# A change to a kernel

A Trainium2 kernel in raw Bass. Each change is traced through the code before it is run; then its result is given, and at the end why.

## The inputs

From the reference program:

~~~python
kernel_name = 'mk_seq_postln_d1_jaxref_r8_28b925'
_drawn_inputs = setup_inputs
def setup_inputs(seed: int=0):
    np.random.seed(seed)
    _w = jnp.asarray
    def _L0_attn_setup():
        import math
        import jax, jax.numpy as jnp
        import numpy as np
        B, T, C, H = (8, 128, 128, 16)
        HD = C // H
        key = jax.random.key(seed)
        ks = jax.random.split(key, 7)
        return {'x': jax.random.normal(ks[0], (B, T, C), dtype=jnp.float32), 'Wattn': jax.random.normal(ks[1], (C, 3 * C), dtype=jnp.float32) * 0.02, 'battn': jax.random.normal(ks[2], (3 * C,), dtype=jnp.float32) * 0.02, 'Wproj': jax.random.normal(ks[3], (C, C), dtype=jnp.float32) * 0.02, 'bproj': jax.random.normal(ks[4], (C,), dtype=jnp.float32) * 0.02, 'embk': jax.random.normal(ks[5], (T, HD), dtype=jnp.float32) * 0.02, 'embv': jax.random.normal(ks[6], (T, HD), dtype=jnp.float32) * 0.02}
    _L0_attn_in = _L0_attn_setup()
    def _L0_ffn_setup():
        import jax, jax.numpy as jnp
        import numpy as np
        B, S, H, I, E_ROUTED, TOP_K = (8, 256, 128, 256, 8, 2)
        def _expert(x, Wg, Wu, Wd):
            return jax.nn.silu(x @ Wg.T) * (x @ Wu.T) @ Wd.T
        key = jax.random.key(seed)
        ks = jax.random.split(key, 9)
        s = 0.02
        return {'x': jax.random.normal(ks[0], (B, S, H), dtype=jnp.float32), 'Wg_s': jax.random.normal(ks[1], (I, H), dtype=jnp.float32) * s, 'Wu_s': jax.random.normal(ks[2], (I, H), dtype=jnp.float32) * s, 'Wd_s': jax.random.normal(ks[3], (H, I), dtype=jnp.float32) * s, 'Wg': jax.random.normal(ks[4], (E_ROUTED, I, H), dtype=jnp.float32) * s, 'Wu': jax.random.normal(ks[5], (E_ROUTED, I, H), dtype=jnp.float32) * s, 'Wd': jax.random.normal(ks[6], (E_ROUTED, H, I), dtype=jnp.float32) * s, 'Wr': jax.random.normal(ks[7], (E_ROUTED, H), dtype=jnp.float32) * s, 'rb': jnp.zeros((E_ROUTED,), dtype=jnp.float32)}
    _L0_ffn_in = _L0_ffn_setup()
    _d = {'L0_attn_x': _L0_attn_in['x'], 'L0_attn_Wattn': _L0_attn_in['Wattn'], 'L0_attn_battn': _L0_attn_in['battn'], 'L0_attn_Wproj': _L0_attn_in['Wproj'], 'L0_attn_bproj': _L0_attn_in['bproj'], 'L0_attn_embk': _L0_attn_in['embk'], 'L0_attn_embv': _L0_attn_in['embv'], 'L0_ffn_Wg_s': _L0_ffn_in['Wg_s'], 'L0_ffn_Wu_s': _L0_ffn_in['Wu_s'], 'L0_ffn_Wd_s': _L0_ffn_in['Wd_s'], 'L0_ffn_Wg': _L0_ffn_in['Wg'], 'L0_ffn_Wu': _L0_ffn_in['Wu'], 'L0_ffn_Wd': _L0_ffn_in['Wd'], 'L0_ffn_Wr': _L0_ffn_in['Wr'], 'L0_ffn_rb': _L0_ffn_in['rb']}
    _x0 = _d['L0_attn_x']
    _d['L0_attn_x'] = jax.random.normal(jax.random.fold_in(jax.random.key(seed), 1), (16, 256, 128), dtype=_x0.dtype)
    del _x0
    return _d
def setup_inputs(seed=0):
    import zlib
    import numpy as np
    out = dict(_drawn_inputs(seed))
    spreads = {'L0_ffn_rb': (0.0, 0.8)}
    factors = {'L0_attn_Wattn': 7.242,
     'L0_attn_battn': 8.0,
     'L0_attn_Wproj': 6.179,
     'L0_attn_bproj': 2.747,
     'L0_attn_embk': 8.0,
     'L0_attn_embv': 8.0,
     'L0_ffn_Wg_s': 6.703,
     'L0_ffn_Wu_s': 6.509,
     'L0_ffn_Wd_s': 6.449,
     'L0_ffn_Wg': 8.0,
     'L0_ffn_Wu': 8.0,
     'L0_ffn_Wd': 8.0,
     'L0_ffn_Wr': 8.0}
    for name, (base, spread) in spreads.items():
        noise = np.random.default_rng([zlib.crc32(name.encode()), seed]).standard_normal(out[name].shape)
        drawn = base * np.exp(spread * noise) if base else spread * noise
        out[name] = jnp.asarray(drawn.astype(out[name].dtype))
    for name, factor in factors.items():
        out[name] = (out[name] * factor).astype(out[name].dtype)
    return out
~~~

## The kernel

This version passes the check below. Parts that the changes do not touch are left out, as marked.

~~~python
# ... lines 1 to 4 stand in the diff
ACT = mybir.ActivationFunctionType
AX = mybir.AxisListType
F32 = mybir.dt.float32
F16 = mybir.dt.float16
BF16 = mybir.dt.bfloat16
P = 128
EPS = 1e-5
def attention_and_experts(nc, x, xT, Wqkv, bqk, bv, Wp, bp, ekrows, evrows, Wup, Wdn, WrT, rb,
                          ident_in, m8_in, mh_in, sel8_in, causal_in, tri_in, out):
    B, T, C = x.shape
    H = 16
    D = C // H
    REL = T - P
    G = T // 8
    PAIRS = G // 2
    SCALE = 1.0 / float(D) ** 0.5
    E1 = Wup.shape[2]
    E = E1 - 1
    I = Wup.shape[3]
    TILES = B * T // P
    assert C == P and T == 2 * P and D == 8 and I == 2 * P and REL == P
    outer = ExitStack()
    with outer:
        def sem(name):
            return outer.enter_context(nc.semaphore(name))
        def keep(name, shape, dt):
            return outer.enter_context(nc.sbuf_tensor(name, shape, dt))
        R = keep("R", [P, TILES, C], F32)
        xTh = keep("xTh", [P, TILES * P], F16)
        xTl = keep("xTl", [P, TILES * P], F16)
        wuph = keep("wuph", [P, 2, E1, I], F16)
        wupl = keep("wupl", [P, 2, E1, I], F16)
        wrh = keep("wrh", [P, E], F16)
        wrl = keep("wrl", [P, E], F16)
# ... lines 39 to 44 stand in the diff
        att = ExitStack()
        with att:
            def sb(name, shape, dt):
                return att.enter_context(nc.sbuf_tensor(name, shape, dt))
# ... lines 49 to 55 stand in the diff
            bp_bc = sb("bp_bc", [P, C], F32)
            m8 = sb("m8", [P, P], F16)
            mh = sb("mh", [P, P], F16)
# ... lines 59 to 62 left out
            ekh = sb("ekh", [P, ESW], F16)
            ekl = sb("ekl", [P, ESW], F16)
            evw = sb("evw", [P, 2, 16, 8, D], F32)
            xTb = [sb(f"xTb{i}", [P, T], F32) for i in range(2)]
            xb = sb("xb", [P, 2, C], F32)
            qs = sb("qs", [P, 2, T], F16)
            qbd = [sb(f"qbd{i}", [P, 2, G, P], F16) for i in range(2)]
            q2rep = sb("q2rep", [P, H, T], F16)
            q2 = [sb(f"q2_{i}", [P, G, P], F16) for i in range(2)]
            kf = sb("kf", [P, T], F32)
            khi = [sb(f"khi{i}", [P, T], F16) for i in range(2)]
            klo = [sb(f"klo{i}", [P, T], F16) for i in range(2)]
            v1 = [sb(f"v1_{i}", [P, 2, H, 32], F32) for i in range(2)]
            nmax = sb("nmax", [P, G], F32)
            WB = [P * (g // (G // 2) + 1) for g in range(G)]
            PB = [sum(WB[:g]) for g in range(G)]
            prob = sb("prob", [P, sum(WB)], F32)
# ... lines 80 to 103 stand in the diff
            ek_ready = sem("ek_ready")
            bks_ready = sem("bks_ready")
            xT_in = [sem("xT_in0"), sem("xT_in1")]
            xb_in = sem("xb_in")
            qk_ready = sem("qk_ready")
            hi_done = sem("hi_done")
# ... lines 110 to 121 left out
            tr_ready = sem("tr_ready")
            tr_out_a = sem("tr_out_a")
            tr_out_v = sem("tr_out_v")
# ... lines 125 to 131 stand in the diff
            qbdl_done = sem("qbdl_done")
            st_done = sem("st_done")
            ln_chain = sem("ln_chain")
# ... lines 135 to 143 left out
            ORDER = [15, 14, 13, 12, 11, 10, 1, 0, 9, 8, 3, 2, 7, 6, 5, 4]
            assert sorted(ORDER) == list(range(PAIRS))
            def bank(o, par):
# ... lines 147 to 158 left out
            Y_SPILLS = 4 + 16
# ... lines 160 to 171 left out
            block = att.enter_context(nc.Block())
            @block.sync
            def _(sp):
# ... lines 175 to 183 left out
                def spread_q(m, par):
# ... lines 185 to 187 left out
                    for a in range(2):
                        src = qd[par][a].rearrange("d h t -> d (h t)")
# ... lines 190 to 197 left out
                def spill_y2(n, par, half, rs):
                    if half == 0:
                        y_out_wait(sp, n, Y_ACT[-1])
                        y_out_wait(sp, n, Y_DVE[-1])
                    for r in rs:
                        row, tt = 64 * half + D * r, 7 - r
                        at = P * half + 16 * tt
                        sp.dma_start(y2d[par].rearrange("h d t -> d h t")[:, :, at:at + 16],
                                     z2[row:row + D, :, tt, :]).then_inc(y_spill, 16)
                def back_y(n, par):
                    sp.wait_ge(y_spill, (n + 1) * (16 * Y_SPILLS))
                    sp.wait_ge(yT_done, n + 1)
                    for dst, src in ((yT1, y1d[par][:, 0:D, :]), (den, y1d[par][:, D:2 * D, :]), (yT2, y2d[par])):
                        sp.dma_start(dst[:, :], src).then_inc(y_back, 16)
# ... lines 212 to 231 left out
                sp.dma_start(wqkv[:, :], Wqkv).then_inc(early_in, 16)
                sp.dma_start(bqk_col[:, :], bqk).then_inc(early_in, 16)
                sp.dma_start(bv_bc[:, :], bv.partition_broadcast(P)).then_inc(early_in, 16)
                for dst, src in ((mh, mh_in), (m8, m8_in), (ek32, ekrows), (sel8, sel8_in), (causal, causal_in),
                                 (ident, ident_in)):
                    sp.dma_start(dst[:, :], src).then_inc(const_in, 16)
                spill_q(0, 0)
                spread_q(0, 0)
                step(0, 0, first=True)
                with sp.Fori(0, B // 2 - 1, 1) as i:
# ... lines 242 to 250 stand in the diff
                pool.dma_start(bp_bc[:, :], bp.partition_broadcast(P)).then_inc(late_in, 16)
                pool.wait_ge(q2rep_in, 32)
                pool.dma_start(evw[:, :, :, :, :].rearrange("p b j r d -> p (b j r d)"), evrows).then_inc(late_in, 16)
                pool.dma_start(wp[:, :], Wp).then_inc(late_in, 16)
                pool.dma_start(wup32, Wup[:, 0, :, :]).then_inc(wup_in, 16)
                pool.dma_start(wr32[:, :], WrT).then_inc(moe_weights_in, 16)
                pool.dma_start(rb_bc[:, :], rb.partition_broadcast(P)).then_inc(moe_weights_in, 16)
                pool.dma_start(tri[:, :, :].rearrange("p a b -> p (a b)"), tri_in).then_inc(moe_weights_in, 16)
# ... lines 259 to 267 left out
                def residual(n):
                    pool.wait_ge(xb_in, n * 16 + 16)
                    pool.wait_ge(r_done, n + 1)
                    nc.gpsimd.tensor_tensor(xpb[:, :, :], xb[:, :, :], bp_bc[:, :].unsqueeze(1).broadcast_to([P, 2, C]),
                                            ALU.add).then_inc(xpb_done, 1)
# ... lines 273 to 297 left out
            def _(pe):
# ... lines 299 to 310 left out
                def project_out(n, m):
                    pe.wait_ge(yT_done, n + 2)
                    pe.wait_ge(v_done, m)
                    pe.wait_ge(xl_done, n + 1)
                    nc.tensor.matmul(XB[:, 0:C], yT[:, 0:P], wp[:, :], start=True, stop=True)
                    nc.tensor.matmul(XB[:, C:2 * C], yT[:, P:T], wp[:, :], start=True,
                                     stop=True).then_inc(proj_ready, 1)
                def turn_rows(n):
                    pe.wait_ge(x1_done, n + 1)
                    for i in range(2):
                        last = nc.tensor.transpose(XB[:, P * i:P * i + P], rt[:, i, :], ident[:, :])
                    last.then_inc(xturn_ready, 1)
# ... lines 323 to 355 left out
                def content(n, par, k, blk):
# ... lines 357 to 360 left out
                    src = (pt1 if blk else pt0)[:, :].rearrange("p (g h t) -> p g h t", h=H, t=8)
                    for jj in range(2):
                        for hq in range(4):
                            h = 4 * (2 * k + jj) + hq
                            o = bank(k, par)[32 * hq:32 * hq + 32, T * jj + P * blk:T * jj + T]
                            last = nc.tensor.matmul(o, v1[par][:, blk, h, :], src[:, :, h, :],
                                                    start=(jj == 0 and blk == 1), stop=(blk == 0),
                                                    skip_group_check=True, tile_position=(0, 32 * hq))
                    if blk == 0:
                        last.then_inc(y_ready, 1)
                def relative(n, par, loads):
# ... lines 372 to 375 left out
                    for k in loads:
                        if k >= 4:
                            y_out_wait(pe, n, k - 4)
                        for jj in range(4):
                            j = 4 * (k - 2) + jj
                            for half, blk in ((0, 0), (1, 0), (1, 1)):
                                lhs = evw[:, 1 - (half - blk), 15 - j, :, :].rearrange("p r d -> p (r d)")
                                src = p1[:, :, j // 8, :, j % 8] if blk else p0[:, half, :, j // 8, :, j % 8]
                                last = nc.tensor.matmul(bank(k, par)[64 * half:64 * half + 64, P * jj:P * jj + P], lhs, src,
                                                        start=(jj == 0 and blk == 0), stop=(half == blk),
                                                        skip_group_check=True, tile_position=(0, 64 * half))
                        last.then_inc(y_ready, 1)
                def step(n, par, halfm, first=False, last=False):
# ... lines 389 to 410 left out
                    if not first:
                        turn_rows(n - 1)
# ... lines 413 to 418 left out
                step(0, 0, 0, first=True)
                with pe.Fori(0, B // 2 - 1, 1) as i:
# ... lines 421 to 428 stand in the diff
                    act.wait_ge(qk_ready, m + 1)
                    if not (isinstance(m, int) and m == 0):
# ... lines 431 to 433 left out
                    nc.scalar.activation(khi[par][:, :], XB[:, T:2 * T], ACT.Identity, bias=bks_col[:, 0:1],
                                         scale=SCALE).then_inc(hi_done, 1)
# ... lines 436 to 444 left out
                def turned(n, k):
                    g0, blk = GROUPS[k]
                    act.wait_ge(tr_ready, n * NG + k + 1)
                    dst = pt1[:, P * (g0 - G // 2):P * (g0 - G // 2) + 512] if blk else pt0[:, P * g0:P * g0 + 512]
                    nc.scalar.activation(dst, TB[k % 3][:, :], ACT.Copy).then_inc(tr_out_a, 1)
                def step(n, par, first=False, last=False):
# ... lines 451 to 460 left out
                    for k in Y_ACT:
# ... lines 462 to 464 left out
                        else:
                            j0 = 4 * (k - 2)
                            nc.scalar.activation(z2[:, :, :, j0:j0 + 4].rearrange("p h t j -> p j t h"),
                                                 bank(k, par)[:, :].rearrange("p (j t h) -> p j t h", j=4, t=8),
                                                 ACT.Copy).then_inc(y_out_a, 1)
                    if not first:
                        rows_hi(n - 1)
                def rows_hi(n):
                    act.wait_ge(xturn_ready, n + 1)
                    nc.scalar.activation(xTh[:, bass.ds(n * T, T)], XB[:, 0:T], ACT.Copy).then_inc(xh_done, 1)
# ... lines 475 to 478 left out
                step(0, 0, first=True)
                with act.Fori(0, B // 2 - 1, 1) as i:
# ... lines 481 to 487 stand in the diff
                    dve.wait_ge(hi_done, m + 1)
                    if not (isinstance(m, int) and m == 0):
                        dve.wait_ge(qbdl_done, m)
                    nc.vector.scalar_tensor_tensor(out=qs[:, 1, :], in0=XB[:, 0:T], scalar=bqk_col[:, 0:1],
                                                   in1=qs[:, 0, :], op0=ALU.add, op1=ALU.subtract).then_inc(qlo_done, 1)
                    if not (isinstance(m, int) and m == 0):
                        dve.wait_ge(klo_done, m)
                    nc.vector.tensor_scalar(kf[:, :], XB[:, T:2 * T], bqk_col[:, 1:2], SCALE, ALU.add,
                                            ALU.mult).then_inc(kf_done, 1)
# ... lines 497 to 528 left out
                def turned(n, k):
                    g0, blk = GROUPS[k]
                    dve.wait_ge(tr_ready, n * NG + k + 1)
                    dst = pt1[:, P * (g0 - G // 2):P * (g0 - G // 2) + 512] if blk else pt0[:, P * g0:P * g0 + 512]
                    nc.vector.tensor_copy(dst, TB[k % 3][:, :]).then_inc(tr_out_v, 1)
                def invert(n, half):
                    dve.wait_ge(y_back, n * 48 + 48)
                    nc.vector.reciprocal(rden[:, P * half:P * half + P], den[:, P * half:P * half + P]).then_inc(rden_done, 1)
                def normalise(n):
                    nc.vector.tensor_tensor(ysum[:, :], yT1[:, :], yT2[:, :], ALU.add).then_inc(ysum_done, 1)
                    dve.wait_ge(ysum_done, n + 1)
                    dve.wait_ge(rden_done, n * 2 + 2)
                    nc.vector.tensor_tensor(yT[:, :], ysum[:, :], rden[:, :], ALU.mult).then_inc(yT_done, 1)
                def residual(n):
                    dve.wait_ge(proj_ready, n + 1)
                    dve.wait_ge(xpb_done, n + 1)
                    nc.vector.tensor_tensor(rt[:, :, :], XB[:, 0:2 * C].rearrange("p (i c) -> p i c", i=2),
# ... lines 546 to 552 stand in the diff
                    last.then_inc(x1_done, 1)
                def keep_rows(n):
                    dve.wait_ge(x1_done, n + 1)
                    dve.wait_ge(w_split, 4)
                    nc.vector.tensor_copy(R[:, bass.ds(n * 2, 2), :], rt[:, :, :]).then_inc(st_done, 1)
                def rows_lo(n):
                    dve.wait_ge(xh_done, n + 1)
                    nc.vector.tensor_tensor(xTl[:, bass.ds(n * T, T)], XB[:, 0:T], xTh[:, bass.ds(n * T, T)],
                                            ALU.subtract).then_inc(xl_done, 1)
# ... lines 562 to 611 left out
                nc.vector.tensor_tensor(qbd[0][:, 1, :, :].rearrange("p g (h t) -> p g h t", h=H),
                                        qs[:, 1, :].rearrange("p (g t) -> p g t", t=8).unsqueeze(2)
                                        .broadcast_to([P, G, H, 8]),
                                        mh[:, :].rearrange("p (h t) -> p h t", h=H).unsqueeze(1)
                                        .broadcast_to([P, G, H, 8]), ALU.mult).then_inc(qbdl_done, 1)
                nc.vector.tensor_copy(ekh[:, :], ek32[:, :]).then_inc(ek_ready, 1)
                dve.wait_ge(ek_ready, 1)
                nc.vector.tensor_tensor(ekl[0:64, :], ek32[0:64, :], ekh[0:64, :], ALU.subtract).then_inc(ek_ready, 1)
                for p in range(PIECES):
                    mask_q2(0, 0, p)
                step(0, 0, first=True)
                with dve.Fori(0, B // 2 - 1, 1) as i:
# ... lines 624 to 672 stand in the diff
            return ctx.enter_context(nc.sbuf_tensor(name, shape, dt))
        def ps(name):
# ... lines 675 to 719 stand in the diff
                    sp.dma_start(o[:, bass.ds((i * 2 + par) * CH, CH), :], acc[par][:, :, :]).then_inc(stored[par], 16)
            sp.wait_ge(stored[0], 16 * (NCH // 2))
# ... lines 722 to 853 stand in the diff
    import ml_dtypes
    import numpy as np
    import concourse.bacc as bacc
    from concourse.bass_utils import run_bass_kernel_spmd
    f = lambda a: np.ascontiguousarray(np.asarray(a))
    x = f(L0_attn_x)
    B, T, C = x.shape
    E = L0_ffn_Wr.shape[0]
    bqkv = f(L0_attn_battn)
    last = L0_attn_embk.shape[0] - 1
# ... lines 864 to 879 left out
    tri = np.broadcast_to(np.tril(np.ones((E, E), np.float32), -1).reshape(1, -1), (128, E * E))
# ... lines 881 to 895 left out
~~~

## The check

Each version is built for the chip and then run in the instruction-level simulator with its race detector on. The run must end, and the outputs must be finite and agree with the reference within bounds. A version can fail by a data race, a semaphore race, a deadlock, NaN or inf, wrong values, a read of memory that it has not written, or a refusal by the build. The simulator fills memory that was never written with NaN and refuses most reads of bytes that still belong to an earlier tile. The race detector takes semaphore waits and drains, with what follows from them, as order. Queue order serves between TensorE's matmuls and transposes, except in the row-tile case below; on another engine it does not order a compute instruction's write after an earlier compute instruction's read, whatever the distance. It also counts as data races, when nothing orders them, two engines on one PSUM bank and 32-partition quadrant, reads included; two matmuls from different row tiles of one tiling mode into one bank and quadrant; and two Pool instructions in which different Q7 cores both read or both write the same 16 partitions, the cores being counted from each operand's start partition. A wait on an engine's compute instruction covers its earlier compute instructions. Most reads of SBUF or PSUM bytes last written under another tensor's name are refused, padding included.

## Change 1, to the kernel above

~~~diff
--- before.py
+++ after.py
@@ -1,4 +1,5 @@
 from contextlib import ExitStack
+from types import SimpleNamespace
 import concourse.bass as bass
 from concourse import mybir
 ALU = mybir.AluOpType
@@ -39,6 +40,22 @@
         rb_bc = keep("rb_bc", [P, E], F32)
         ident = keep("ident", [P, P], F32)
         tri = keep("tri", [P, E, E], F32)
+        z2 = keep("z2", [P, H, 8, 16], F32)
+        yT1 = keep("yT1", [P, T], F32)
+        yT2 = keep("yT2", [P, T], F32)
+        den = keep("den", [P, T], F32)
+        ysum = keep("ysum", [P, T], F32)
+        rden = keep("rden", [P, T], F32)
+        yT = keep("yT", [P, T], F32)
+        xpb = keep("xpb", [P, 2, C], F32)
+        rt = keep("rt", [P, 2, C], F32)
+        lnst = keep("lnst", [P, 2, 6], F32)
+        lnmv = keep("lnmv", [P, 2, 2], F32)
+        lntmp = keep("lntmp", [P, 4, 2], F32)
+        wp = keep("wp", [P, C], F32)
+        y1d = [nc.dram_tensor(f"y1d{i}", [H, 2 * D, T], F32, kind="Internal").ap() for i in range(2)]
+        y2d = [nc.dram_tensor(f"y2d{i}", [H, D, T], F32, kind="Internal").ap() for i in range(2)]
+        y_spill = sem("y_spill")
         moe_weights_in = sem("moe_weights_in")
         w_split = sem("w_split")
         const_in = sem("const_in")
@@ -49,7 +66,6 @@
             wup32 = R[:, TILES - E1 * I // C:TILES, :].rearrange("p (e k) c -> p e (k c)", e=E1)
             wr32 = sb("wr32", [P, E], F32)
             wqkv = sb("wqkv", [P, 3 * C], F32)
-            wp = sb("wp", [P, C], F32)
             bqk_col = sb("bqk_col", [P, 2], F32)
             bks_col = sb("bks_col", [P, 1], F32)
             bv_bc = sb("bv_bc", [P, C], F32)
@@ -80,24 +96,10 @@
             pt0 = sb("pt0", [P, G * P], F32)
             pt1 = sb("pt1", [P, G * P // 2], F32)
             z1 = sb("z1", [P, H // 4, T], F32)
-            z2 = sb("z2", [P, H, 8, 16], F32)
-            yT1 = sb("yT1", [P, T], F32)
-            yT2 = sb("yT2", [P, T], F32)
-            den = sb("den", [P, T], F32)
-            ysum = sb("ysum", [P, T], F32)
-            rden = sb("rden", [P, T], F32)
-            yT = sb("yT", [P, T], F32)
-            xpb = sb("xpb", [P, 2, C], F32)
-            rt = sb("rt", [P, 2, C], F32)
-            lnst = sb("lnst", [P, 2, 6], F32)
-            lnmv = sb("lnmv", [P, 2, 2], F32)
-            lntmp = sb("lntmp", [P, 4, 2], F32)
             S = [att.enter_context(nc.psum_tensor(f"S{i}", [P, 512], F32)) for i in range(4)]
             TB = [att.enter_context(nc.psum_tensor(f"TB{i}", [P, 512], F32)) for i in range(3)]
             XB = att.enter_context(nc.psum_tensor("XB", [P, 512], F32))
             qd = [nc.dram_tensor(f"qd{i}", [2, D, H, T], F16, kind="Internal").ap() for i in range(2)]
-            y1d = [nc.dram_tensor(f"y1d{i}", [H, 2 * D, T], F32, kind="Internal").ap() for i in range(2)]
-            y2d = [nc.dram_tensor(f"y2d{i}", [H, D, T], F32, kind="Internal").ap() for i in range(2)]
             early_in = sem("early_in")
             late_in = sem("late_in")
             zeroed = sem("zeroed")
@@ -125,7 +127,6 @@
             y_ready = sem("y_ready")
             y_out_a = sem("y_out_a")
             y_out_v = sem("y_out_v")
-            y_spill = sem("y_spill")
             y_back = sem("y_back")
             ysum_done = sem("ysum_done")
             rden_done = sem("rden_done")
@@ -242,9 +243,6 @@
                     step(i * 2 + 1, 1)
                     step(i * 2 + 2, 0)
                 step(B - 1, 1, last=True)
-                spill_y2(B - 1, 1, 0, range(8))
-                spill_y2(B - 1, 1, 1, range(8))
-                back_y(B - 1, 1)
             @block.gpsimd
             def _(pool):
                 nc.gpsimd.memset(prob[:, :], 0.0).then_inc(zeroed, 1)
@@ -421,8 +419,6 @@
                     step(i * 2 + 1, 1, i + 1)
                     step(i * 2 + 2, 0, i + 1)
                 step(B - 1, 1, 0, last=True)
-                project_out(B - 1, B)
-                turn_rows(B - 1)
             @block.scalar
             def _(act):
                 def split_hi(m, par):
@@ -481,7 +477,6 @@
                     step(i * 2 + 1, 1)
                     step(i * 2 + 2, 0)
                 step(B - 1, 1, last=True)
-                rows_hi(B - 1)
             @block.vector
             def _(dve):
                 def split_lo(m, par):
@@ -546,7 +541,8 @@
                                             xpb[:, :, :], ALU.add).then_inc(r_done, 1)
                 def layer_norm(n):
                     dve.wait_ge(r_done, n + 2)
-                    normalise_rows(nc, dve, ln_chain, n * LN_STEPS(2), rt, 2, lnst, lnmv, lntmp)
+                    for stage in range(LN_STAGES):
+                        normalise_rows(nc, dve, ln_chain, n * LN_STEPS(2), rt, 2, lnst, lnmv, lntmp, stage)
                     for i in range(2):
                         last = nc.vector.tensor_scalar(rt[:, i, :], rt[:, i, :], lnmv[:, i, 0:1], lntmp[:, 1, i:i + 1],
                                                        ALU.subtract, ALU.mult)
@@ -624,49 +620,49 @@
                     step(i * 2 + 1, 1)
                     step(i * 2 + 2, 0)
                 step(B - 1, 1, last=True)
-                invert(B - 1, 0)
-                invert(B - 1, 1)
-                normalise(B - 1)
-                residual(B - 1)
-                layer_norm(B - 1)
-                keep_rows(B - 1)
-                rows_lo(B - 1)
-        experts(nc, sem, E, E1, I, TILES, R, xTh, xTl, wuph, wupl, Wdn, wrh, wrl, rb_bc, tri, out)
+        last = SimpleNamespace(y_spill=y_spill, y_spilled=16 * (Y_SPILLS * (B - 1) + 4), y1d=y1d[1], y2d=y2d[1], z2=z2,
+                               yT1=yT1, yT2=yT2, den=den, ysum=ysum, rden=rden, yT=yT, wp=wp, xpb=xpb, rt=rt, lnst=lnst,
+                               lnmv=lnmv, lntmp=lntmp, ident=ident, T=T)
+        experts(nc, sem, last, E, E1, I, TILES, R, xTh, xTl, wuph, wupl, Wdn, wrh, wrl, rb_bc, tri, out)
 CONSTS = 16 * 6
 LATE = 16 * 3
 ZEROS = 1 + 3
+LN_STAGES = 4
 def LN_STEPS(rows):
     return 2 * rows + 12
-def normalise_rows(nc, dve, chain, base, src, rows, st, mv, tmp):
-    done = [0]
+def normalise_rows(nc, dve, chain, base, src, rows, st, mv, tmp, stage):
+    done = [0 if stage == 0 else 2 * rows + 3 * stage]
     def link(ins):
         done[0] += 1
         ins.then_inc(chain, 1)
     def linked(ins):
         link(ins)
         dve.wait_ge(chain, base + done[0])
-    for i in range(rows):
-        link(nc.vector.bn_stats(st[:, i, :], src[:, i, :]))
-    dve.wait_ge(chain, base + done[0])
-    nc.vector.memset(tmp[:, 3, 0:1], 0.0)
-    for i in range(rows):
-        link(nc.vector.bn_aggr(mv[:, i, :], st[:, i, :]))
-    dve.wait_ge(chain, base + done[0])
     ve, r, t = tmp[:, 0, 0:rows], tmp[:, 1, 0:rows], tmp[:, 2, 0:rows]
-    I32 = mybir.dt.int32
-    linked(nc.vector.tensor_scalar(ve, mv[:, :, 1], EPS, None, ALU.add))
-    linked(nc.vector.tensor_scalar(t.bitcast(I32), ve.bitcast(I32), 1, None, ALU.logical_shift_right))
-    linked(nc.vector.tensor_scalar(r.bitcast(I32), t.bitcast(I32), -1.0, float(0x5f3759df), ALU.mult, ALU.add))
-    for _ in range(3):
+    if stage == 0:
+        for i in range(rows):
+            link(nc.vector.bn_stats(st[:, i, :], src[:, i, :]))
+        dve.wait_ge(chain, base + done[0])
+        nc.vector.memset(tmp[:, 3, 0:1], 0.0)
+        for i in range(rows):
+            link(nc.vector.bn_aggr(mv[:, i, :], st[:, i, :]))
+        dve.wait_ge(chain, base + done[0])
+        I32 = mybir.dt.int32
+        linked(nc.vector.tensor_scalar(ve, mv[:, :, 1], EPS, None, ALU.add))
+        linked(nc.vector.tensor_scalar(t.bitcast(I32), ve.bitcast(I32), 1, None, ALU.logical_shift_right))
+        linked(nc.vector.tensor_scalar(r.bitcast(I32), t.bitcast(I32), -1.0, float(0x5f3759df), ALU.mult, ALU.add))
+        assert done[0] == 2 * rows + 3
+    else:
         linked(nc.vector.scalar_tensor_tensor(out=t, in0=r, scalar=-0.5, in1=r, op0=ALU.mult, op1=ALU.mult))
         linked(nc.vector.tensor_tensor(t, t, ve, ALU.mult))
         linked(nc.vector.scalar_tensor_tensor(out=r, in0=t, scalar=1.5, in1=r, op0=ALU.add, op1=ALU.mult))
-    assert done[0] == LN_STEPS(rows)
-def experts(nc, sem, E, E1, I, TILES, R, xTh, xTl, wuph, wupl, Wdn, wrh, wrl, rb_bc, tri, out):
+def experts(nc, sem, last, E, E1, I, TILES, R, xTh, xTl, wuph, wupl, Wdn, wrh, wrl, rb_bc, tri, out):
     C = P
     CH = 4
     NCH = TILES // CH
     TOK = CH * P
+    T = last.T
+    NL = TILES - T // P
     ctx = ExitStack()
     with ctx:
         def sb(name, shape, dt):
@@ -675,45 +671,79 @@
             return ctx.enter_context(nc.psum_tensor(name, [P, 512], F32))
         acc = [sb(f"acc{i}", [P, CH, C], F32) for i in range(2)]
         wdn32 = sb("wdn32", [P, E1, 2, C], F32)
+        wdnh = sb("wdnh", [P, E1, 2, C], F16)
+        wdnl = sb("wdnl", [P, E1, 2, C], F16)
         lnst = sb("lnst2", [P, CH, 6], F32)
         lnmv = sb("lnmv2", [P, CH, 2], F32)
         lntmp = sb("lntmp2", [P, 4, CH], F32)
         logit = sb("logit", [P, TILES, E], F32)
         pr = sb("pr", [P, TILES, E], F32)
-        gt = sb("gt", [P, TILES, E, E], F32)
-        eq = sb("eq", [P, TILES, E, E], F32)
-        rank = sb("rank", [P, TILES, E], F32)
-        cw = sb("cw", [P, TILES, E1], F32)
+        prc = sb("prc", [P, CH, E], F32)
+        gt = sb("gt", [P, CH, E, E], F32)
+        eq = sb("eq", [P, CH, E, E], F32)
+        rank = sb("rank", [P, CH, E], F32)
         cwc = [sb(f"cwc{i}", [P, CH, E1], F32) for i in range(2)]
         sg = [sb(f"sg{i}", [P, TOK], F32) for i in range(3)]
-        hid = [sb(f"hid{i}", [P, TOK], F32) for i in range(6)]
-        GB = [ps(f"GB{i}") for i in range(3)]
+        hid = [sb(f"hid{i}", [P, TOK], F32) for i in range(3)]
+        hidh = [sb(f"hidh{i}", [P, TOK], F16) for i in range(6)]
+        hidl = [sb(f"hidl{i}", [P, TOK], F16) for i in range(6)]
+        GB = [ps(f"GB{i}") for i in range(2)]
         UB = [ps(f"UB{i}") for i in range(3)]
         DB = [ps(f"DB{i}") for i in range(2)]
+        MX = ps("MX")
+        LG = MX[:, T:T + TILES * E]
         wdn_in = sem("wdn_in")
+        wdnh_done = sem("wdnh_done")
+        wdnl_done = sem("wdnl_done")
         logit_ready = sem("logit_ready")
         logit_done = sem("logit_done")
         pr_done = sem("pr_done")
-        rank_steps = sem("rank_steps")
-        cw_done = sem("cw_done")
-        cwc_done = sem("cwc_done")
+        rank_chain = sem("rank_chain")
+        ones_done = sem("ones_done")
         acc_in = sem("acc_in")
         up_ready = sem("up_ready")
         silu_done = sem("silu_done")
         hid_done = sem("hid_done")
+        hi_done = sem("hidh_done")
+        lo_done = sem("hidl_done")
         down_ready = sem("down_ready")
         acc_done = sem("acc_done")
         ln_chain = sem("ln_chain2")
         fin_done = sem("fin_done")
         stored = [sem("stored0"), sem("stored1")]
+        last_spill = sem("last_spill")
+        last_back = sem("last_back")
+        last_chain = sem("last_chain")
+        last_y = sem("last_y")
+        last_proj = sem("last_proj")
+        last_r = sem("last_r")
+        last_ln = sem("last_ln")
+        last_x1 = sem("last_x1")
+        last_turned = sem("last_turned")
+        last_xh = sem("last_xh")
+        last_xl = sem("last_xl")
         UNITS = 2 * E1
         SUMS = E1 * CH
+        WPARTS = ((0, 2), (2, E1))
+        assert E1 % 2 == 1 and UNITS % 6 == 0
         block = ctx.enter_context(nc.Block())
         @block.sync
         def _(sp):
             o = out.rearrange("b (i p) c -> p (b i) c", p=P)
-            for a, b in ((0, 1), (1, E1)):
+            for a, b in WPARTS:
                 sp.dma_start(wdn32[:, a:b, :, :], Wdn[:, a:b, :, :]).then_inc(wdn_in, 16)
+            D = last.y2d.shape[1]
+            for half in range(2):
+                for r in range(8):
+                    row, tt = 64 * half + D * r, 7 - r
+                    at = P * half + 16 * tt
+                    sp.dma_start(last.y2d.rearrange("h d t -> d h t")[:, :, at:at + 16],
+                                 last.z2[row:row + D, :, tt, :]).then_inc(last_spill, 16)
+            sp.wait_ge(last.y_spill, last.y_spilled)
+            sp.wait_ge(last_spill, 16 * 16)
+            for dst, src in ((last.yT1, last.y1d[:, 0:D, :]), (last.den, last.y1d[:, D:2 * D, :]),
+                             (last.yT2, last.y2d)):
+                sp.dma_start(dst[:, :], src).then_inc(last_back, 16)
             with sp.Fori(0, NCH // 2, 1) as i:
                 for par in range(2):
                     sp.wait_ge(fin_done, (i * 2 + par + 1) * CH)
@@ -722,132 +752,245 @@
             sp.wait_ge(stored[1], 16 * (NCH // 2))
         @block.tensor
         def _(pe):
-            def up(c, e, k, first):
-                u = 2 * e + k
+            def up(c, u, first):
+                e, k = u // 2, u % 2
+                if u >= 2 or not first:
+                    pe.wait_ge(silu_done, c * UNITS + u - 1)
                 if u >= 3 or not first:
                     pe.wait_ge(hid_done, c * UNITS + u - 2)
-                for w, bank in ((0, GB[u % 3]), (1, UB[u % 3])):
+                for w, bank in ((0, GB[u % 2]), (1, UB[u % 3])):
                     wh = wuph[:, w, e, P * k:P * k + P]
                     wl = wupl[:, w, e, P * k:P * k + P]
                     nc.tensor.matmul(bank[:, :], wh, xTh[:, bass.ds(c * TOK, TOK)], start=True, stop=False)
                     nc.tensor.matmul(bank[:, :], wh, xTl[:, bass.ds(c * TOK, TOK)], start=False, stop=False)
-                    last = nc.tensor.matmul(bank[:, :], wl, xTh[:, bass.ds(c * TOK, TOK)], start=False, stop=True)
-                last.then_inc(up_ready, 1)
-            def down(c, e, par, first):
-                pe.wait_ge(hid_done, c * UNITS + 2 * e + 2)
+                    end = nc.tensor.matmul(bank[:, :], wl, xTh[:, bass.ds(c * TOK, TOK)], start=False, stop=True)
+                end.then_inc(up_ready, 1)
+            def down(c, e, par, first=False):
+                pe.wait_ge(hi_done, c * UNITS + 2 * e + 2)
+                pe.wait_ge(lo_done, c * UNITS + 2 * e + 2)
                 if e >= 2 or not first:
                     pe.wait_ge(acc_done, c * SUMS + (e - 1) * CH)
-                elif e == 0:
-                    pe.wait_ge(wdn_in, 32)
-                else:
-                    pe.wait_ge(logit_done, 1)
+                if first and e == 0:
+                    pe.wait_ge(wdnl_done, 1)
+                if first and e == WPARTS[1][0]:
+                    pe.wait_ge(wdnl_done, 2)
+                ew = e % E1
                 for i in range(CH):
                     for k in range(2):
-                        u = 2 * e + k
-                        last = nc.tensor.matmul(DB[(e + par) % 2][:, P * i:P * i + P], hid[u % 6][:, P * i:P * i + P],
-                                                wdn32[:, e, k, :], start=(k == 0), stop=(k == 1))
-                last.then_inc(down_ready, 1)
-            def router():
-                for t in range(TILES):
-                    o = DB[1][:, E * t:E * t + E]
+                        hh, hl = (t[(2 * e + k) % 6][:, P * i:P * i + P] for t in (hidh, hidl))
+                        o = DB[(e + par) % 2][:, P * i:P * i + P]
+                        nc.tensor.matmul(o, hh, wdnh[:, ew, k, :], start=(k == 0), stop=False)
+                        nc.tensor.matmul(o, hh, wdnl[:, ew, k, :], start=False, stop=False)
+                        end = nc.tensor.matmul(o, hl, wdnh[:, ew, k, :], start=False, stop=(k == 1))
+                end.then_inc(down_ready, 1)
+            def router(t0, t1):
+                for t in range(t0, t1):
+                    o = LG[:, E * t:E * t + E]
                     xh, xl = xTh[:, P * t:P * t + P], xTl[:, P * t:P * t + P]
-                    nc.tensor.matmul(o, xh, wrh[:, :], start=(t == 0), stop=False, skip_group_check=True)
+                    nc.tensor.matmul(o, xh, wrh[:, :], start=(t == t0), stop=False, skip_group_check=True)
                     nc.tensor.matmul(o, xh, wrl[:, :], start=False, stop=False, skip_group_check=True)
-                    last = nc.tensor.matmul(o, xl, wrh[:, :], start=False, stop=True, skip_group_check=True)
-                last.then_inc(logit_ready, 1)
+                    end = nc.tensor.matmul(o, xl, wrh[:, :], start=False, stop=True, skip_group_check=True)
+                end.then_inc(logit_ready, 1)
             def chunk(c, par, first=False):
                 for e in range(E1):
-                    up(c, e, 0, first)
-                    up(c, e, 1, first)
-                    if e:
-                        down(c, e - 1, par, first)
-                down(c, E1 - 1, par, first)
-            router()
+                    up(c, 2 * e, first)
+                    if e >= 2 or not first:
+                        down(c, e - 2, par, first)
+                    up(c, 2 * e + 1, first)
+                    if first and e == 4:
+                        pe.wait_ge(last_y, 1)
+                        pe.wait_ge(logit_done, 1)
+                        nc.tensor.matmul(MX[:, 0:C], last.yT[:, 0:P], last.wp[:, :], start=True, stop=True)
+                        nc.tensor.matmul(MX[:, C:2 * C], last.yT[:, P:T], last.wp[:, :], start=True,
+                                         stop=True).then_inc(last_proj, 1)
+                    if first and e == 7:
+                        pe.wait_ge(last_x1, 2)
+                        for i in range(2):
+                            end = nc.tensor.transpose(MX[:, P * i:P * i + P], last.rt[:, i, :], last.ident[:, :])
+                        end.then_inc(last_turned, 1)
+                if first:
+                    pe.wait_ge(last_xh, 1)
+                    pe.wait_ge(last_xl, 1)
+                    router(CH, TILES)
+            router(0, CH)
             chunk(0, 0, first=True)
             chunk(1, 1)
             with pe.Fori(1, NCH // 2, 1) as i:
                 chunk(i * 2, 0)
                 chunk(i * 2 + 1, 1)
+            down(NCH, -2, 0)
+            down(NCH, -1, 0)
         @block.scalar
         def _(act):
+            def weights_hi(part):
+                a, b = WPARTS[part]
+                act.wait_ge(wdn_in, 16 * (part + 1))
+                nc.scalar.activation(wdnh[:, a:b, :, :], wdn32[:, a:b, :, :], ACT.Copy).then_inc(wdnh_done, 1)
+            def silu(c, u, first):
+                act.wait_ge(up_ready, c * UNITS + u + 1)
+                if u >= 3 or not first:
+                    act.wait_ge(hid_done, c * UNITS + u - 2)
+                nc.scalar.activation(sg[u % 3][:, :], GB[u % 2][:, :], ACT.Silu).then_inc(silu_done, 1)
+            def hi(c, u, first):
+                act.wait_ge(hid_done, c * UNITS + u + 1)
+                if u >= 6 or not first:
+                    act.wait_ge(down_ready, c * E1 + (u - 6) // 2 + 1)
+                nc.scalar.activation(hidh[u % 6][:, :], hid[u % 3][:, :], ACT.Copy).then_inc(hi_done, 1)
+            def chunk(c, first=False, second=False):
+                for u in range(UNITS):
+                    silu(c, u, first)
+                    if u or not first:
+                        hi(c, u - 1, first)
+                    if first and u == 1:
+                        weights_hi(0)
+                    if first and u == 3:
+                        weights_hi(1)
+                    if first and u == 15:
+                        act.wait_ge(last_turned, 1)
+                        nc.scalar.activation(xTh[:, P * NL:P * NL + T], MX[:, 0:T], ACT.Copy).then_inc(last_xh, 1)
+                    if second and u == 1:
+                        act.wait_ge(logit_done, 2)
+                        nc.scalar.activation(pr[:, CH:, :], logit[:, CH:, :], ACT.Sigmoid).then_inc(pr_done, 1)
             act.wait_ge(logit_done, 1)
-            nc.scalar.activation(pr[:, :, :], logit[:, :, :], ACT.Sigmoid).then_inc(pr_done, 1)
-            def chunk(c, first=False):
+            nc.scalar.activation(pr[:, 0:CH, :], logit[:, 0:CH, :], ACT.Sigmoid).then_inc(pr_done, 1)
+            chunk(0, first=True)
+            chunk(1, second=True)
+            with act.Fori(2, NCH, 1) as c:
+                chunk(c)
+            hi(NCH, -1, False)
+        @block.gpsimd
+        def _(pool):
+            def lo(c, u):
+                pool.wait_ge(hi_done, c * UNITS + u + 1)
+                nc.gpsimd.tensor_tensor(hidl[u % 6][:, :], hid[u % 3][:, :], hidh[u % 6][:, :],
+                                        ALU.subtract).then_inc(lo_done, 1)
+            with pool.Fori(0, NCH, 1) as c:
                 for u in range(UNITS):
-                    act.wait_ge(up_ready, c * UNITS + u + 1)
-                    if u >= 3 or not first:
-                        act.wait_ge(hid_done, c * UNITS + u - 2)
-                    nc.scalar.activation(sg[u % 3][:, :], GB[u % 3][:, :], ACT.Silu).then_inc(silu_done, 1)
-            chunk(0, first=True)
-            with act.Fori(1, NCH, 1) as c:
-                chunk(c)
+                    lo(c, u)
         @block.vector
         def _(dve):
+            def weights_lo(part):
+                a, b = WPARTS[part]
+                dve.wait_ge(wdnh_done, part + 1)
+                nc.vector.tensor_tensor(wdnl[:, a:b, :, :], wdn32[:, a:b, :, :], wdnh[:, a:b, :, :],
+                                        ALU.subtract).then_inc(wdnl_done, 1)
             def hidden(c, u, first):
                 dve.wait_ge(silu_done, c * UNITS + u + 1)
-                if u >= 6 or not first:
-                    dve.wait_ge(down_ready, c * E1 + (u - 6) // 2 + 1)
-                nc.vector.tensor_tensor(hid[u % 6][:, :], sg[u % 3][:, :], UB[u % 3][:, :], ALU.mult).then_inc(hid_done, 1)
+                if u >= 3 or not first:
+                    dve.wait_ge(lo_done, c * UNITS + u - 2)
+                nc.vector.tensor_tensor(hid[u % 3][:, :], sg[u % 3][:, :], UB[u % 3][:, :], ALU.mult).then_inc(hid_done, 1)
             def add(c, e, par):
                 dve.wait_ge(down_ready, c * E1 + e + 1)
-                if e:
+                if e != 0:
                     dve.wait_ge(acc_done, c * SUMS + e * CH)
+                ew = e % E1
+                bank = DB[(e + par) % 2] if e >= 0 else DB[(e + 1 - par) % 2]
                 for i in range(CH):
-                    nc.vector.scalar_tensor_tensor(out=acc[par][:, i, :], in0=DB[(e + par) % 2][:, P * i:P * i + P],
-                                                   scalar=cwc[par][:, i, e:e + 1], in1=acc[par][:, i, :],
+                    nc.vector.scalar_tensor_tensor(out=acc[par][:, i, :], in0=bank[:, P * i:P * i + P],
+                                                   scalar=cwc[par][:, i, ew:ew + 1], in1=acc[par][:, i, :],
                                                    op0=ALU.mult, op1=ALU.add).then_inc(acc_done, 1)
             def begin(c, par):
                 if not isinstance(c, int) or c >= 2:
                     dve.wait_ge(stored[par], (c - par) * 8)
                 nc.vector.tensor_copy(acc[par][:, :, :], R[:, bass.ds(c * CH, CH), :]).then_inc(acc_in, 1)
-                nc.vector.tensor_copy(cwc[par][:, :, :], cw[:, bass.ds(c * CH, CH), :]).then_inc(cwc_done, 1)
+            def rank_experts(c, par):
+                mine = prc[:, :, :].unsqueeze(3).broadcast_to([P, CH, E, E])
+                other = prc[:, :, :].unsqueeze(2).broadcast_to([P, CH, E, E])
+                dve.wait_ge(pr_done, 1 if isinstance(c, int) and c == 0 else 2)
+                nc.vector.tensor_copy(prc[:, :, :], pr[:, bass.ds(c * CH, CH), :]).then_inc(rank_chain, 1)
+                dve.wait_ge(rank_chain, c * 7 + 1)
+                nc.vector.tensor_tensor(gt[:, :, :, :], other, mine, ALU.is_gt).then_inc(rank_chain, 1)
+                nc.vector.tensor_tensor(eq[:, :, :, :], other, mine, ALU.is_equal).then_inc(rank_chain, 1)
+                dve.wait_ge(rank_chain, c * 7 + 3)
+                nc.vector.tensor_tensor(eq[:, :, :, :], eq[:, :, :, :], tri[:, :, :].unsqueeze(1).broadcast_to([P, CH, E, E]),
+                                        ALU.mult).then_inc(rank_chain, 1)
+                dve.wait_ge(rank_chain, c * 7 + 4)
+                nc.vector.tensor_tensor(gt[:, :, :, :], gt[:, :, :, :], eq[:, :, :, :], ALU.add).then_inc(rank_chain, 1)
+                dve.wait_ge(rank_chain, c * 7 + 5)
+                nc.vector.tensor_reduce(rank[:, :, :], gt[:, :, :, :], AX.X, ALU.add).then_inc(rank_chain, 1)
+                dve.wait_ge(rank_chain, c * 7 + 6)
+                nc.vector.scalar_tensor_tensor(out=cwc[par][:, :, 1:E1], in0=rank[:, :, :], scalar=1.5, in1=prc[:, :, :],
+                                               op0=ALU.is_lt, op1=ALU.mult).then_inc(rank_chain, 1)
+            def start_sums(c):
                 dve.wait_ge(acc_in, c + 1)
-                dve.wait_ge(cwc_done, c + 1)
-            def finish(c, par):
-                dve.wait_ge(acc_done, (c + 1) * SUMS)
-                normalise_rows(nc, dve, ln_chain, c * LN_STEPS(CH), acc[par], CH, lnst, lnmv, lntmp)
+                dve.wait_ge(rank_chain, c * 7 + 7)
+            def finish(c, par, stage):
+                if stage == 0:
+                    dve.wait_ge(acc_done, (c + 1) * SUMS)
+                if stage < LN_STAGES:
+                    normalise_rows(nc, dve, ln_chain, c * LN_STEPS(CH), acc[par], CH, lnst, lnmv, lntmp, stage)
+                    return
                 for i in range(CH):
                     nc.vector.tensor_scalar(acc[par][:, i, :], acc[par][:, i, :], lnmv[:, i, 0:1],
                                             lntmp[:, 1, i:i + 1], ALU.subtract, ALU.mult).then_inc(fin_done, 1)
-            def chunk(c, par, first=False):
+            def last_normalise():
+                dve.wait_ge(last_back, 48)
+                nc.vector.tensor_tensor(last.ysum[:, :], last.yT1[:, :], last.yT2[:, :], ALU.add).then_inc(last_chain, 1)
+                nc.vector.reciprocal(last.rden[:, :], last.den[:, :]).then_inc(last_chain, 1)
+                dve.wait_ge(last_chain, 2)
+                nc.vector.tensor_tensor(last.yT[:, :], last.ysum[:, :], last.rden[:, :], ALU.mult).then_inc(last_y, 1)
+            def last_layer_norm():
+                dve.wait_ge(last_proj, 1)
+                nc.vector.tensor_tensor(last.rt[:, :, :], MX[:, 0:2 * C].rearrange("p (i c) -> p i c", i=2),
+                                        last.xpb[:, :, :], ALU.add).then_inc(last_r, 1)
+                dve.wait_ge(last_r, 1)
+                for stage in range(LN_STAGES):
+                    normalise_rows(nc, dve, last_ln, 0, last.rt, 2, last.lnst, last.lnmv, last.lntmp, stage)
+                for i in range(2):
+                    nc.vector.tensor_scalar(last.rt[:, i, :], last.rt[:, i, :], last.lnmv[:, i, 0:1],
+                                            last.lntmp[:, 1, i:i + 1], ALU.subtract, ALU.mult).then_inc(last_x1, 1)
+            def last_rows():
+                dve.wait_ge(last_x1, 2)
+                nc.vector.tensor_copy(R[:, NL:TILES, :], last.rt[:, :, :]).then_inc(last_chain, 1)
+                dve.wait_ge(last_xh, 1)
+                nc.vector.tensor_tensor(xTl[:, P * NL:P * NL + T], MX[:, 0:T], xTh[:, P * NL:P * NL + T],
+                                        ALU.subtract).then_inc(last_xl, 1)
+                dve.wait_ge(last_chain, 3)
+            def add_bias(t0, t1):
+                nc.vector.tensor_tensor(logit[:, t0:t1, :], LG[:, E * t0:E * t1].rearrange("p (t e) -> p t e", e=E),
+                                        rb_bc[:, :].unsqueeze(1).broadcast_to([P, t1 - t0, E]), ALU.add).then_inc(logit_done, 1)
+            def chunk(c, par, first=False, second=False):
                 for e in range(E1):
                     hidden(c, 2 * e, first)
+                    if e >= 2:
+                        add(c, e - 2, par)
+                    elif not first:
+                        add(c, e - 2, 1 - par)
                     hidden(c, 2 * e + 1, first)
                     if e == 0:
                         begin(c, par)
-                    if e:
-                        add(c, e - 1, par)
-                    if e == 1 and not first:
-                        finish(c - 1, 1 - par)
-                add(c, E1 - 1, par)
-            def rank_experts():
-                dve.wait_ge(pr_done, 1)
-                mine = pr[:, :, :].unsqueeze(3).broadcast_to([P, TILES, E, E])
-                other = pr[:, :, :].unsqueeze(2).broadcast_to([P, TILES, E, E])
-                nc.vector.tensor_tensor(gt[:, :, :, :], other, mine, ALU.is_gt).then_inc(rank_steps, 1)
-                nc.vector.tensor_tensor(eq[:, :, :, :], other, mine, ALU.is_equal).then_inc(rank_steps, 1)
-                dve.wait_ge(rank_steps, 3)
-                nc.vector.tensor_tensor(eq[:, :, :, :], eq[:, :, :, :], tri[:, :, :].unsqueeze(1).broadcast_to([P, TILES, E, E]),
-                                        ALU.mult).then_inc(rank_steps, 1)
-                dve.wait_ge(rank_steps, 4)
-                nc.vector.tensor_tensor(gt[:, :, :, :], gt[:, :, :, :], eq[:, :, :, :], ALU.add).then_inc(rank_steps, 1)
-                dve.wait_ge(rank_steps, 5)
-                nc.vector.tensor_reduce(rank[:, :, :], gt[:, :, :, :], AX.X, ALU.add).then_inc(rank_steps, 1)
-                dve.wait_ge(rank_steps, 6)
-                nc.vector.scalar_tensor_tensor(out=cw[:, :, 1:E1], in0=rank[:, :, :], scalar=1.5, in1=pr[:, :, :],
-                                               op0=ALU.is_lt, op1=ALU.mult).then_inc(cw_done, 1)
-                dve.wait_ge(cw_done, 1)
-            nc.vector.memset(cw[:, :, 0:1], 1.0).then_inc(rank_steps, 1)
+                        if first:
+                            weights_lo(0)
+                        if second:
+                            dve.wait_ge(logit_ready, 2)
+                            add_bias(CH, TILES)
+                    if e == 1:
+                        rank_experts(c, par)
+                        start_sums(c)
+                        if first:
+                            weights_lo(1)
+                    if 2 <= e <= 2 + LN_STAGES and not first:
+                        finish(c - 1, 1 - par, e - 2)
+                    if first and e == 3:
+                        last_normalise()
+                    if first and e == 5:
+                        last_layer_norm()
+                    if first and e == 8:
+                        last_rows()
+            for par in range(2):
+                nc.vector.memset(cwc[par][:, :, 0:1], 1.0).then_inc(ones_done, 1)
+            dve.wait_ge(ones_done, 2)
             dve.wait_ge(logit_ready, 1)
-            nc.vector.tensor_tensor(logit[:, :, :], DB[1][:, 0:TILES * E].rearrange("p (t e) -> p t e", e=E),
-                                    rb_bc[:, :].unsqueeze(1).broadcast_to([P, TILES, E]), ALU.add).then_inc(logit_done, 1)
-            rank_experts()
+            add_bias(0, CH)
             chunk(0, 0, first=True)
-            chunk(1, 1)
+            chunk(1, 1, second=True)
             with dve.Fori(1, NCH // 2, 1) as i:
                 chunk(i * 2, 0)
                 chunk(i * 2 + 1, 1)
-            finish(NCH - 1, 1)
+            add(NCH, -2, 1)
+            add(NCH, -1, 1)
+            for stage in range(LN_STAGES + 1):
+                finish(NCH - 1, 1, stage)
 def kernel(L0_attn_x, L0_attn_Wattn, L0_attn_battn, L0_attn_Wproj, L0_attn_bproj, L0_attn_embk,
            L0_attn_embv, L0_ffn_Wg_s, L0_ffn_Wu_s, L0_ffn_Wd_s, L0_ffn_Wg, L0_ffn_Wu, L0_ffn_Wd,
            L0_ffn_Wr, L0_ffn_rb):
~~~

### Trace

1. Hunks in order.
- Import of `SimpleNamespace`.
- `z2`, `yT1`, `yT2`, `den`, `ysum`, `rden`, `yT`, `xpb`, `rt`, `lnst`, `lnmv`, `lntmp`, `wp`, `y1d`, `y2d` and `y_spill` move from `att` to `outer`.
- The tail of image B-1 leaves sync, tensor, scalar and vector.
- `normalise_rows` is cut into 4 stages.
- `experts` gets `last`, fp16 pairs `wdnh`/`wdnl` and `hidh`/`hidl`, per-chunk ranking, and bank `MX` (GB 2 + UB 3 + DB 2 + MX 1 = 8 banks).
- `Wdn` loads as (0,2),(2,9) on `wdn_in`. The last-image tail runs inside chunk 0. A Pool loop is new, and down and add lag by two experts.

2. Does the y spill count still fit? Per image it is 16*20 = 320. The removed `spill_y2(B-1, ...)` gave 16 DMAs, so the total becomes 5120 - 256 = 4864. `y_spilled` = 16*(20*15+4) = 4864. `last_spill` gets 16 DMAs and is waited at 256, the full total. `last_back` gets 3 and is waited at 48. All of these are whole sums, so no partial count is used.

3. The four z1 spills may be in flight when `att` closes. Could expert tensors land on `z1`? Ahead of `z1` stand at least qbd 32768, q2 16384, q2rep 8192, prob 24576, pt0 16384, pt1 8192, evw 8192 and v1 8192, over 120 KiB. The expert tensors sum to about 51.9 KB: acc 4096, wdn32 9216, wdnh and wdnl 9216, four sets of 6144, and small ones. No overlap with `z1`. `y_spill` is in `outer`, so its late increments land on a live semaphore.

4. Bank `MX`. `router(0, CH)` writes columns 256 to 287, and DVE reads them and raises `logit_done` to 1. PE waits for `last_y` and `logit_done` 1 before projecting. DVE reads after `last_proj`, and PE transposes after `last_x1` 2. ACT reads after `last_turned`, DVE after `last_xh`, and PE waits for `last_xh` and `last_xl` before `router(CH, TILES)`. Its `start=(t == t0)` clears the bank's bits, so later tiles overwrite and then accumulate. No two engines meet in the bank.

5. Ring indices. `up` u=2 waits silu 1, which frees GB[0]; u=3 waits hid 1, which frees UB[0]. At c=1, u=0 these are 17 and 16, correct since 18 divides by 2 and 3. `hi(1,-1)` uses hidh[5] and hid[2], which is unit 17, and waits down_ready 9-4+1 = 6, which frees unit 11. `down(c,-2,par)` uses bank par; DVE's `add(c,-2,1-par)` computes (-2+par)%2 = par. The tail `down(NCH,-2,0)` and `add(NCH,-2,1)` both use bank 0. `ew` is 7, then 8. The waits on `acc_done`, c*36-12 and c*36-8, cover experts 5 and 6 of the chunk before.

6. Is `hidl` protected from being overwritten under a matmul? Pool waits only for `hi_done`. The matching `hi` waited for `down_ready` of unit u-6, so the order follows through ACT. `hid[u%3]` is rewritten after `lo_done` u-2, and `lo` itself follows `hi`, so both readers are covered.

7. Cycle check in chunk 0. PE at e=4, after up(9), waits `last_y`. DVE gives it after hidden(7) and add(1), both of which depend on earlier PE work. DVE at e=5 needs up(11) and `last_proj`, both issued by then. PE at e=7 waits `last_x1`, given by DVE at e=5. ACT at u=15 waits `last_turned`, issued after up(15). DVE at e=8 needs silu(17), which follows. In chunk 1, DVE waits `logit_ready` 2 after hidden(1), and PE's router precedes up(1,0). ACT's wait for `logit_done` 2 comes after silu(1) and hi(0). No cycle.

8. Layer norm stages with rows=4: stage 0 ends at 11, and the others start at 11, 14 and 17 and end at 20 = `LN_STEPS(4)`. With rows=2: 7, 10, 13, 16. Each step is waited before the next. Ranking gives 7 increments per chunk, and `start_sums` waits c*7+7. `cwc[par]` column 0 is set before the loop.

9. Weight loads. Sync issues, with no wait between:
`for a, b in WPARTS: sp.dma_start(wdn32[:, a:b, ...]).then_inc(wdn_in, 16)`.
Two DMAs are in flight on one semaphore, which can reach 32. The old consumer was `pe.wait_ge(wdn_in, 32)`, the full total. The new consumer is ACT: `act.wait_ge(wdn_in, 16 * (part + 1))`, so part 0 waits for 16. Can 16 be met by something other than the first load? The Trainium skill's page "DMA: Bandwidth & Descriptors" says that a DMA runs on up to 16 engines finishing independently, that completion is not FIFO per issuing engine, and that two DMAs in flight sharing one semaphore let such a wait pass before the first has landed. Increments of `wdn32[:, 2:9]` can therefore complete the 16 while `wdn32[:, 0:2]` is still arriving. ACT then copies unlanded bytes.

10. Does anything else order the first load before `weights_hi(0)`? Before it ACT has waited for `logit_done` 1, `up_ready` 2 and `hid_done` 1, which come from PE and DVE chains that never touch `wdn_in`. Nothing holds back the second load either: sync issues it immediately. The wait at 16 stays ambiguous. Part 1's wait for 32 is a full total and is sound.

11. Other shared DMA semaphores. `stored[par]` is split by parity, and `begin(c)` waits (c-par)*8, which is 16 at c=2. The next store on that semaphore follows `fin_done` of a chunk started only after that wait, so one DMA is in flight per semaphore.

12. Last rows. `R[:, 30:32]` is written in chunk 0 and read by `begin(7)`, after `last_chain` 3. `xTh` and `xTl` tiles 30 and 31 are read by PE after `last_xh` and `last_xl`. Pool's subtraction touches only SBUF, so it is legal for that engine.

13. Weighing. Counts, banks, rings and stages all close. The open point is `wait_ge(wdn_in, 16)` with two unordered DMAs incrementing `wdn_in`. It exists in the program on every schedule as a wait that different increments can meet. The possible early read of `wdn32` is its consequence. The forecast is a semaphore race on `wdn_in`, ranked above the resulting data race.

Verdict before the run: it fails with a semaphore race (chance of passing: 9 in 100).

### Result

The version failed with a semaphore race.

~~~text
SemaphoreRace: Activation (I-5008) waits for semaphore $147 wdn_in >= 16, which can be met by SP (I-3152) (incremented it to 16) and also by SP (I-3153) (incremented it to 32): on hardware the wait may pass after either.
~~~

## Trying a fix

Step 9 found this: Activation's wait for `wdn_in` >= 16 is `weights_hi(0)`, and SP's I-3152 and I-3153 are the two `WPARTS` loads. A repair can use one semaphore per load. The other shared DMA semaphores in `experts` are waited only at full totals or split by parity.

~~~diff
--- before.py
+++ after.py
@@ -693,5 +693,5 @@
         MX = ps("MX")
         LG = MX[:, T:T + TILES * E]
-        wdn_in = sem("wdn_in")
+        wdn_in = [sem("wdn_in0"), sem("wdn_in1")]
         wdnh_done = sem("wdnh_done")
         wdnl_done = sem("wdnl_done")
@@ -731,6 +731,6 @@
         def _(sp):
             o = out.rearrange("b (i p) c -> p (b i) c", p=P)
-            for a, b in WPARTS:
-                sp.dma_start(wdn32[:, a:b, :, :], Wdn[:, a:b, :, :]).then_inc(wdn_in, 16)
+            for part, (a, b) in enumerate(WPARTS):
+                sp.dma_start(wdn32[:, a:b, :, :], Wdn[:, a:b, :, :]).then_inc(wdn_in[part], 16)
             D = last.y2d.shape[1]
             for half in range(2):
@@ -825,5 +825,5 @@
             def weights_hi(part):
                 a, b = WPARTS[part]
-                act.wait_ge(wdn_in, 16 * (part + 1))
+                act.wait_ge(wdn_in[part], 16)
                 nc.scalar.activation(wdnh[:, a:b, :, :], wdn32[:, a:b, :, :], ACT.Copy).then_inc(wdnh_done, 1)
             def silu(c, u, first):
~~~

Each load now raises its own semaphore to 16, and `weights_hi(part)` waits for that full count, so no other increment can meet either wait. Both loads stay in flight together and the split weights keep their early start. One more semaphore is taken, a small cost. The remaining risk is a second fault, in the new rings, in bank `MX` or in the relocated tail, that the first stop hid; the recount of their waits shows none. Chance of passing: 86 in 100.

The patched version passed the check.

The run confirms that a semaphore per load ends the race; it was a simulator run, and the patched version was not run on a chip. The patch cures the fault, because each wait now asks for the full count of its one DMA. It gives up only one more semaphore and adds no order: both loads still go out together and the split weights stay. The printed code shows no other place to mend.

## Why change 1 failed

The deciding rule is in the Trainium skill's page "DMA: Bandwidth & Descriptors": of a DMA's own increments, only the full count shows that its data has landed, and another DMA in flight on the same semaphore can fill that count.

Before the change the one consumer, `pe.wait_ge(wdn_in, 32)`, asked for the total of both loads, so no order between them was needed.

A chip would be exposed too: ACT could copy parts of `wdn32[:, 0:2, :, :]` that have not landed into `wdnh`, which can give wrong products for the first two experts. How often that would happen was not measured.

The trace in hindsight. The forecast was right, and steps 9 and 10 decided it.

Step 8 is false in "Each step is waited before the next". In stage 0 the `bn_stats` and `bn_aggr` instructions use `link`, so each group of `rows` is waited once at its end, and the `memset` has no increment. The counts given there (11, 14, 17, 20 and 7, 10, 13, 16) recount correctly, and nothing is harmed.

The recounts of 4864, 51.9 KB, `down_ready` 6 and the `acc_done` waits hold. The patched version keeps the code of steps 2 to 8, 11 and 12, so its pass settles their doubts for the checker.

To carry over. When a change splits or moves the consumer of several DMAs that share one semaphore, check that each wait still asks for the full total of all increments that can be in flight. A wait for a partial total needs its own semaphore for each DMA, or an order that puts the uncounted increments after the wait or after the increments that the wait counts.
